# A change to a kernel

A Trainium2 kernel in raw Bass. Each change is traced through the code before it is run; then its result is given, and at the end why.

## The inputs

The reference program's inputs, by name, type and shape:

~~~text
x: float32 [12500, 160]
src: int32 [212500]
dst: int32 [212500]
edge_attr_3: float32 [212500, 3]
edge_attr_4: float32 [212500, 4]
edge_attr_64: float32 [212500, 64]
node_vec1: float32 [12500, 1]
L0_gnn_ln1_w0: float32 [64]
L0_gnn_ln1_b0: float32 [64]
L0_gnn_ln1_w1: float32 [32]
L0_gnn_ln2_w0: float32 [64]
L0_gnn_ln2_b0: float32 [64]
L0_gnn_ln2_w1: float32 [32]
L0_gnn_msrc_ws: float32 [64, 64]
L0_gnn_msrc_wv: float32 [32, 32]
L0_gnn_mdst_ws: float32 [64, 64]
L0_gnn_mdst_bs: float32 [64]
L0_gnn_mdst_wv: float32 [32, 32]
L0_gnn_rw1: float32 [64, 64]
L0_gnn_rb1: float32 [64]
L0_gnn_rg1: float32 [64]
L0_gnn_rbe1: float32 [64]
L0_gnn_rw2: float32 [64, 64]
L0_gnn_rb2: float32 [64]
L0_gnn_rg2: float32 [64]
L0_gnn_rbe2: float32 [64]
L0_gnn_rw3: float32 [64, 224]
L0_gnn_roff: float32 [224]
L0_gnn_lin_ws: float32 [96, 128]
L0_gnn_lin_bs: float32 [128]
L0_gnn_lin_wv: float32 [128, 32]
L0_gnn_alpha_dot: float32 [8, 8]
L0_gnn_proj_ws: float32 [64, 64]
L0_gnn_proj_bs: float32 [64]
L0_gnn_proj_wv: float32 [32, 32]
L0_gnn_f1_ws: float32 [64, 192]
L0_gnn_f1_bs: float32 [192]
L0_gnn_f1_wv: float32 [32, 64]
L0_gnn_f2_ws: float32 [128, 64]
L0_gnn_f2_bs: float32 [64]
L0_gnn_f2_wv: float32 [64, 32]
L1_gnn_lin1_ws: float32 [64, 64]
L1_gnn_lin1_wv: float32 [32, 32]
L1_gnn_fc_w1: float32 [64, 64]
L1_gnn_fc_w2: float32 [64, 224]
L1_gnn_sc_ws: float32 [64, 96]
L1_gnn_sc_wv: float32 [32, 32]
L1_gnn_lin2_ws: float32 [96, 96]
L1_gnn_lin2_wv: float32 [128, 32]
~~~

## The kernel

This version passes the check below. Parts that the changes do not touch are left out, as marked.

~~~python
from contextlib import ExitStack
import numpy as np
import concourse.bass as bass
from concourse import mybir
F32 = mybir.dt.float32
I32 = mybir.dt.int32
BF16 = mybir.dt.bfloat16
ALU = mybir.AluOpType
ACT = mybir.ActivationFunctionType
AX = mybir.AxisListType
P = 128
Q = 32
NODES, EDGES = 12500, 212500
S, V, D = 64, 32, 3
VD = V * D
FEAT = S + VD
HEADS = 8
WN = 2 * S + 3 * V
TILES = -(-EDGES // P)
BLOCKS = -(-NODES // P)
UNIT = 4
ITER = 2 * UNIT
ITERS = -(-(TILES + BLOCKS - 1) // ITER)
STEPS = ITERS * ITER
STEP_COLS = -(-(STEPS + 2 * ITER) // P)
TABLE = STEP_COLS * P
NB = 7
NODE_ITERS = BLOCKS // NB
assert NODE_ITERS * NB == BLOCKS
EPS = 1e-5
BIG = 1e30
# ... lines 32 to 38 stand in the diff
PAIR_STEPS = PAIR_ITERS * PAIR_ITER
PAIR_COLS = -(-(PAIR_STEPS + SLOTS * PAIR_ITER) // P)
PAIR_TABLE = PAIR_COLS * P
TABLES = "natural_log_exp_and_others"
SILU_TABLES = "silu_and_others"
KEYED = HEADS + 1
MSG = FEAT + HEADS
CHAN = 2 * S + VD + V + VD
CONV_ROW = S + 4 * V
REC = 6
AGG_A, AGG_B = S + VD + V + P, 2 * P
AGG = AGG_A + AGG_B
CONV_PLANES = (1, 2, 0, 1)
PLANE_AT = (3, 1, 2)
def bc(ap, axis, n):
    a = ap.unsqueeze(axis)
    shape = list(a.shape)
    shape[axis] = n
    return a.broadcast_to(shape)
# ... lines 58 to 62 left out
    def sb(self, name, shape, dt=F32):
        return self.ctx.enter_context(self.nc.sbuf_tensor(f"{self.tag}_{name}", shape, dt))
# ... lines 65 to 72 left out
class Chain:
    def __init__(self, engine, sem, turn=0, per=0):
        self.engine, self.sem, self.base, self.n, self.per = engine, sem, turn * per, 0, per
# ... lines 76 to 102 left out
def phase_steps(nc, tag, tiles, cols, spare, dst_first, dst_last, step_tile, step_block, step_base):
    with ExitStack() as ctx:
# ... lines 105 to 117 left out
        acc = a.sb("acc", [P, 3, cols])
# ... lines 119 to 123 left out
        with nc.Block() as block:
# ... lines 125 to 139 left out
            def _(dve):
# ... lines 141 to 161 left out
                for col in range(cols):
                    for n, what in enumerate((ones, dshift)):
                        c.link(v.scalar_tensor_tensor(junk[:, n, :], start[:, :], sf[:, col:col + 1], what[:, :],
                                                      ALU.is_le, ALU.mult, accum_out=acc[:, n, col:col + 1]))
                    if spare:
                        c.link(v.scalar_tensor_tensor(junk[:, 0, :], start[:, :], sf1[:, col:col + 1], dshift[:, :],
                                                      ALU.is_le, ALU.mult, accum_out=acc[:, 2, col:col + 1]))
                c.link(v.tensor_scalar(tf[:, 0, :], acc[:, 0, :], -1.0, None, ALU.add))
                c.link(v.tensor_tensor(tf[:, 1, :], acc[:, 1, :], sf[:, :], ALU.add))
                c.link(v.tensor_scalar(tf[:, 1, :], tf[:, 1, :], float(BLOCKS), None, ALU.min))
                c.link(v.tensor_scalar(tf[:, 2, :], tf[:, 1, :], float(P), None, ALU.mult))
                if spare:
                    c.link(v.tensor_tensor(acc[:, 2, :], acc[:, 2, :], sf1[:, :], ALU.add))
                    c.link(v.tensor_scalar(acc[:, 2, :], acc[:, 2, :], float(BLOCKS), None, ALU.min))
# ... lines 176 to 208 left out
        cols = slice(b % 4 * P, b % 4 * P + P)
        t.transpose(banks[0:VD, 2 + b // 4, cols], src[:, b, S:FEAT], ident[:, :])
        last = t.transpose(banks[0:S, b // 4, cols], src[:, b, 0:S], ident[:, :])
    return last
def turned(banks, rows, first):
    for n, cols in enumerate((4 * P, (NB - 4) * P)):
# ... lines 215 to 220 left out
def phase_nodes_in(nc, x, w, src_table, dst_feat):
    with ExitStack() as ctx:
        a = Arena(nc, ctx, "nin")
        banks = a.banks()
# ... lines 225 to 246 left out
        with nc.Block() as block:
# ... lines 248 to 252 left out
            def _(sp):
                n = 0
                for dst, src in ((w_s[:, 0:S], w["msrc_ws"]), (w_s[:, S:], w["mdst_ws"]), (bias[:, :], spread(w["mdst_bs"])),
                                 (g_s[:, :], col_of(w["ln1_w0"])), (b_s[:, :], col_of(w["ln1_b0"]))):
                    sp.dma_start(dst, src).then_inc(weights, 16)
# ... lines 258 to 324 left out
def phase_edges(nc, attention, x_table, esT, src_dst, geometry, step_tile, step_block, step_base, w,
# ... lines 326 to 334 left out
    with ExitStack() as ctx:
        a = Arena(nc, ctx, "att" if attention else "conv")
        banks = a.banks()
        BX, BV, BM, BW, BT, BL = 0, 1, 2, 3, 4, 6
        ident, number = a.sb("ident", [P, P]), a.sb("number", [P, P])
        net = [a.sb(f"net{n}", [P, P]) for n in range(layers)]
        mean = a.sb("mean", [P, P])
        w_last = a.sb("w_last", [P, WN])
# ... lines 343 to 355 left out
        hid = [a.sb(f"hid{n}", [P, UNIT * P]) for n in range(layers)]
        idx = [a.sb(f"idx{h}", [P, UNIT, 2], I32) for h in range(2)]
        geo = [a.sb(f"geo{h}", [P, UNIT, g_cols]) for h in range(2)]
        src = [a.sb(f"src{h}", [P, UNIT, FEAT]) for h in range(2)]
        dstf, rel = a.sb("dstf", [P, UNIT]), a.sb("rel", [P, UNIT])
        valid = a.sb("valid", [P, 2, UNIT])
        onehot = [a.sb(f"onehot{h}", [P, UNIT * P]) for h in range(2)]
# ... lines 363 to 384 left out
        (cleared, ident_ready, zeroed, weights, prepared, tables, prep_chain, es_landed, x_done, v_done, sq_done,
# ... lines 386 to 388 left out
         ea_done, u2_done, r2_done, sl_done, ad_done, post_done, agg_done, acc_done, first_ready, sp_passed, pool_passed) = (sem[n] for n in names)
# ... lines 390 to 398 left out
        with nc.Block() as block:
            @block.sync
            def _(sp):
# ... lines 402 to 442 left out
                def load_es(j):
                    for u in range(ITER):
                        t = tile_of(ITER * j + u)
                        sp.dma_start(es[u // UNIT * S:u // UNIT * S + S, u % UNIT * P:u % UNIT * P + P],
                                     esT[bass.ds(t, 1), :, :].rearrange("a r p -> (a r) p")).then_inc(es_landed, 16)
# ... lines 448 to 459 left out
                def store(k, h):
                    hold(sp, sp_passed, (post_done, k + 1))
                    sp.dma_start(messages[:, bass.ds(UNIT * k, UNIT), :], msg[h][:, :, :]).then_inc(msg_stored[h], 16)
                    sp.dma_start(keyed[:, bass.ds(UNIT * k, UNIT), :], key[h][:, :, :]).then_inc(key_stored[h], 16)
# ... lines 464 to 469 left out
                with sp.Fori(0, ITERS) as i:
                    for h in range(2):
# ... lines 472 to 474 left out
                        load_half(k, h, wait_idx, lambda: hold(sp, sp_passed, (prod_done, k - 1)))
# ... lines 476 to 489 left out
            def _(pool):
# ... lines 491 to 506 left out
                with pool.Fori(0, ITERS) as i:
                    for h in range(2):
# ... lines 509 to 511 left out
                        else:
                            pool.wait_ge(prod_done, k - 1)
# ... lines 514 to 517 left out
            def _(pe):
# ... lines 519 to 529 left out
                def turn_onehot(k, h):
                    pe.wait_ge(oh_done, k + 1)
# ... lines 532 to 560 left out
                def turn_channels(k, h):
                    pe.wait_ge(prod_done, k + 1)
# ... lines 563 to 584 left out
                def aggregate(k, h):
                    pe.wait_ge(post_done, k + 1)
                    pe.wait_ge(acc_done, UNIT * k + 1)
                    for pair, bank in enumerate((BM, BV)):
                        for n in range(2):
                            u = 2 * pair + n
                            last = t.matmul(banks[:, bank, n * mcols:n * mcols + mcols], onehot[h][:, u * P:u * P + P],
                                            msg[h][:, u, :], start=True, stop=True)
                        last.then_inc(agg_done, 1)
# ... lines 594 to 626 left out
            def _(act):
# ... lines 628 to 651 left out
                def onehot_out(k, h):
                    act.wait_ge(ohT_done, k + 1)
                    s.activation(onehotT[:, :], banks[:, BT, :], ACT.Copy).then_inc(oht_done, 1)
# ... lines 655 to 666 left out
                def channels_out(k):
                    for c, rows in enumerate((P, P, VD)):
                        act.wait_ge(bt_done, 3 * k + c + 1)
                        s.activation(chT[0:rows, c, :], banks[0:rows, BT + c % 2, :], ACT.Copy).then_inc(bev_done, 1)
                def scalars_out(k, h, i):
# ... lines 672 to 674 left out
                    for pair in range(2):
                        bank = banks[:, BL + pair, :].rearrange("p (u c) -> p u c", u=2)
                        us = slice(2 * pair, 2 * pair + 2)
                        if attention:
                            s.activation(ea[:, us, :], bank[:, :, OUT_S:OUT_S + S], ACT.Exp, scale=-1.0).then_inc(ea_done, 1)
# ... lines 680 to 719 left out
            def _(dve):
# ... lines 721 to 750 left out
                else:
# ... lines 752 to 761 left out
                    v.memset(sums[:, :, :], 0.0).then_inc(acc_done, 1)
                v.memset(rowsum[:, :, :], 0.0).then_inc(prepared, 1)
                def one_hots(k, h, i):
                    dve.wait_ge(idx_landed[h], 16 * UNIT * (i + 1))
                    v.tensor_copy(dstf[:, :], idx[h][:, :, 1]).then_inc(df_done, 1)
                    dve.wait_ge(df_done, k + 1)
                    v.tensor_tensor(rel[:, :], dstf[:, :], base[:, bass.ds(UNIT * k, UNIT)], ALU.subtract).then_inc(rel_done, 1)
                    dve.wait_ge(rel_done, k + 1)
                    for u in range(UNIT):
                        last = v.tensor_scalar(onehot[h][:, u * P:u * P + P], number[:, :], rel[:, u:u + 1], None, ALU.is_equal)
                    last.then_inc(oh_done, 1)
                    if attention:
                        v.tensor_scalar(valid[:, 0, :], rel[:, :], 0.0, None, ALU.is_ge).then_inc(val_done, 1)
                        dve.wait_ge(val_done, 2 * k + 1)
                        v.scalar_tensor_tensor(valid[:, 1, :], rel[:, :], float(P - 1), valid[:, 0, :],
                                               ALU.is_le, ALU.mult).then_inc(val_done, 1)
                        dve.wait_ge(val_done, 2 * k + 2)
                        v.scalar_tensor_tensor(dkey[h][:, :], dstf[:, :], 1.0, valid[:, 1, :],
                                               ALU.add, ALU.mult).then_inc(key_done, 1)
                        dve.wait_ge(geo_landed[h], 16 * UNIT * (i + 1))
                        v.tensor_tensor(gsq[:, :, :], geo[h][:, :, :], geo[h][:, :, :], ALU.mult).then_inc(gsq_done, 1)
                        dve.wait_ge(gsq_done, 2 * k + 1)
                        v.tensor_reduce(glen[h][:, :], gsq[:, :, :], AX.X, ALU.add).then_inc(gsq_done, 1)
                        dve.wait_ge(gsq_done, 2 * k + 2)
                        v.tensor_scalar(glen[h][:, :], glen[h][:, :], 1e-12, None, ALU.add).then_inc(glen_done, 1)
# ... lines 787 to 797 left out
                def endpoints(k, h, i):
                    dve.wait_ge(src_landed[h], 16 * UNIT * (i + 1))
                    if attention:
# ... lines 801 to 805 left out
                        for pair in range(2):
                            dve.wait_ge(m_done, 2 * k + pair + 1)
                            us = slice(2 * pair, 2 * pair + 2)
                            v.tensor_tensor(m[:, us, :], banks[:, BM, 0:2 * FEAT].rearrange("p (u c) -> p u c", u=2),
                                            src[h][:, us, :], ALU.add).then_inc(madd_done, 1)
# ... lines 811 to 817 left out
                def products(k, h):
                    raw = m if attention else src[h]
                    dve.wait_ge(madd_done, (2 if attention else 1) * (k + 1))
                    dve.wait_ge(yx_done, k + 1)
                    mv = raw[:, :, S:FEAT].rearrange("p u (c d) -> p u c d", d=D)
                    y = yx[h]
                    v.tensor_tensor(p0[:, :, :, :], mv, bc(y[:, :, 0:3], 2, V), ALU.mult).then_inc(p_done, 1)
                    v.tensor_tensor(p1[:, :, :, :], mv, bc(y[:, :, 1:4], 2, V), ALU.mult)
                    v.tensor_tensor(p2[:, :, :, :], mv, bc(y[:, :, 2:5], 2, V), ALU.mult).then_inc(p_done, 1)
                    dve.wait_ge(p_done, 2 * k + 2)
                    v.tensor_reduce(dot[:, :, :], p0[:, :, :, :], AX.X, ALU.add).then_inc(dot_done, 1)
                    dve.wait_ge(dot_done, k + 1)
                    for d in range(D):
                        last = v.tensor_tensor(p0[:, :, :, d], p1[:, :, :, (d + 1) % 3], p2[:, :, :, (d + 2) % 3], ALU.subtract)
                    last.then_inc(cross_done, 1)
                def weigh(k, h):
# ... lines 834 to 846 left out
                    v.tensor_tensor(ch[h][:, :, C5:CHAN].rearrange("p u (c d) -> p u c d", d=D), p0[:, :, :, :],
                                    bc(wS[:, :, 2 * S + 2 * V:WN], 3, D), ALU.mult).then_inc(prod_done, 1)
# ... lines 849 to 851 left out
                def finish(k, h):
                    dve.wait_ge(act_post, k + 1)
                    for pair in range(2):
                        bank = banks[:, BL + pair, :].rearrange("p (u c) -> p u c", u=2)
                        us = slice(2 * pair, 2 * pair + 2)
# ... lines 857 to 861 left out
                    for pair in range(2):
                        bank = banks[:, BL + pair, :].rearrange("p (u c) -> p u c", u=2)
                        us = slice(2 * pair, 2 * pair + 2)
# ... lines 865 to 870 left out
                    for pair in range(2):
                        bank = banks[:, BL + pair, :].rearrange("p (u c) -> p u c", u=2)
                        us = slice(2 * pair, 2 * pair + 2)
# ... lines 874 to 877 left out
                    v.tensor_tensor(ea[:, :, :], ra[:, :, :], bc(adot[:, :], 1, UNIT), ALU.mult).then_inc(ad_done, 1)
# ... lines 879 to 881 left out
                def accumulate(k):
                    bs = [dve.value_load(blocks_sb[0:1, bass.ds(UNIT * k + u, 1)], min_val=0, max_val=BLOCKS)
                          for u in range(UNIT)]
                    for u in range(UNIT):
                        if u % 2 == 0:
                            dve.wait_ge(agg_done, 2 * k + u // 2 + 1)
                        at = sums[:, bass.ds(bs[u], 1), :].rearrange("p a f -> p (a f)")
                        dve.wait_ge(acc_done, UNIT * k + u + 1)
                        v.tensor_tensor(at, at, banks[:, (BM, BV)[u // 2], u % 2 * mcols:u % 2 * mcols + mcols],
                                        ALU.add).then_inc(acc_done, 1)
# ... lines 892 to 934 left out
def phase_softmax(nc, keyed):
    L = STEPS
    with ExitStack() as ctx:
        a = Arena(nc, ctx, "smax")
        banks = a.banks()
# ... lines 940 to 954 left out
        with nc.Block() as block:
# ... lines 956 to 971 left out
            def _(dve):
# ... lines 973 to 978 left out
                for turn in range(2):
# ... lines 980 to 989 left out
                    dve.wait_ge(ends_turned, turn + 1)
# ... lines 991 to 994 left out
                    dve.wait_ge(enter_turned, turn + 1)
# ... lines 996 to 1005 left out
            def _(pe):
                t = nc.tensor
                pe.wait_ge(ident_ready, 1)
                for turn in range(2):
                    pe.wait_ge(ends_ready, turn + 1)
# ... lines 1011 to 1013 left out
                    pe.wait_ge(carried, turn + 1)
# ... lines 1015 to 1021 left out
def phase_attend(nc, messages, keyed, step_block, step_base, sums):
    BANK = 3
    with ExitStack() as ctx:
        a = Arena(nc, ctx, "attend")
        banks = a.banks()
        number = a.sb("number", [P, P])
# ... lines 1028 to 1031 left out
        rel = [a.sb(f"rel{h}", [P, ITER]) for h in range(2)]
        onehot = [a.sb(f"onehot{h}", [P, ITER, P]) for h in range(2)]
        wm = [a.sb(f"wm{h}", [P, ITER, MSG]) for h in range(2)]
        (tables, numbered, rel_done, oh_done, wm_done, agg_done, acc_done, sp_passed) = (a.sem(n) for n in (
# ... lines 1036 to 1038 left out
        with nc.Block() as block:
            @block.sync
            def _(sp):
                sp.dma_start(blocks_sb[:, :], row_of(step_block)).then_inc(tables, 16)
                sp.dma_start(base[:, :], spread(step_base)).then_inc(tables, 16)
                def load(j, h):
                    sp.dma_start(msg[h][:, :, :], messages[:, bass.ds(ITER * j, ITER), :]).then_inc(landed[h], 16)
                    sp.dma_start(kd[h][:, :, :], view[:, bass.ds(ITER * j, ITER), :]).then_inc(landed[h], 16)
# ... lines 1047 to 1054 left out
            def _(pool):
# ... lines 1056 to 1058 left out
                def weigh(j, h, i):
                    pool.wait_ge(landed[h], 32 * (i + 1))
                    if not isinstance(j, int):
                        pool.wait_ge(agg_done, j - 1)
# ... lines 1063 to 1075 left out
            def _(pe):
                t = nc.tensor
                def aggregate(j, h):
                    pe.wait_ge(oh_done, j + 1)
                    pe.wait_ge(wm_done, j + 1)
                    if not isinstance(j, int):
                        pe.wait_ge(acc_done, ITER * (j - 1))
                    for u in range(ITER):
                        last = t.matmul(banks[:, 3 * h + u // BANK, u % BANK * MSG:u % BANK * MSG + MSG],
                                        onehot[h][:, u, :], wm[h][:, u, :], start=True, stop=True)
                    last.then_inc(agg_done, 1)
# ... lines 1087 to 1092 left out
            def _(dve):
                v = nc.vector
                def one_hots(j, h, i):
                    dve.wait_ge(landed[h], 32 * (i + 1))
                    if not isinstance(j, int):
                        dve.wait_ge(agg_done, j - 1)
                    v.scalar_tensor_tensor(rel[h][:, :], kd[h][:, :, HEADS], -1.0, base[:, bass.ds(ITER * j, ITER)],
                                           ALU.add, ALU.subtract).then_inc(rel_done, 1)
                    dve.wait_ge(rel_done, j + 1)
                    for u in range(ITER):
                        last = v.tensor_scalar(onehot[h][:, u, :], number[:, :], rel[h][:, u:u + 1], None, ALU.is_equal)
                    last.then_inc(oh_done, 1)
                def accumulate(j, h):
                    dve.wait_ge(agg_done, j + 1)
                    for u in range(ITER):
                        b = dve.value_load(blocks_sb[0:1, bass.ds(ITER * j + u, 1)], min_val=0, max_val=BLOCKS)
                        at = sums[:, bass.ds(b, 1), :].rearrange("p a f -> p (a f)")
                        dve.wait_ge(acc_done, ITER * j + u + 1)
                        v.tensor_tensor(at, at, banks[:, 3 * h + u // BANK, u % BANK * MSG:u % BANK * MSG + MSG],
                                        ALU.add).then_inc(acc_done, 1)
                dve.wait_ge(tables, 32)
                dve.wait_ge(numbered, 1)
                v.memset(sums[:, :, :], 0.0).then_inc(acc_done, 1)
# ... lines 1116 to 1124 left out
def phase_nodes_mid(nc, x, attr, w, w1, sums, x_mid, src_table):
# ... lines 1126 to 1128 left out
    with ExitStack() as ctx:
        a = Arena(nc, ctx, "mid")
        banks = a.banks()
# ... lines 1132 to 1151 left out
        wait = lambda e, n, i: e.wait_ge(sem[n], i + 1)
        def bank3(first, b, n=FEAT):
            return banks[:, (first + b // 3) % 8, b % 3 * n:b % 3 * n + n]
        def groups(first, per=3):
            for g in range(0, NB, per):
                yield (first + g // per) % 8, g, min(per, NB - g)
        with nc.Block() as block:
# ... lines 1159 to 1165 left out
            def _(sp):
                done = q("weights")
                n = 0
                for dst, src in ((proj_s[:, :], w["proj_ws"]), (proj_b[:, :], spread(w["proj_bs"])),
# ... lines 1170 to 1173 left out
                    sp.dma_start(dst, src).then_inc(done, 16)
# ... lines 1175 to 1194 left out
            def _(dve):
# ... lines 1196 to 1199 left out
                with dve.Fori(0, NODE_ITERS) as i:
# ... lines 1201 to 1205 left out
                    v.tensor_copy(at[:, :], attr_sb[:, bass.ds(i * NB, NB)])
                    for lo, hi in ((0, S), (S, FEAT)):
                        last = v.tensor_tensor(xn[:, :, lo:hi].rearrange("p b (n c) -> p b n c", n=HEADS),
                                               su[:, :, lo:hi].rearrange("p b (n c) -> p b n c", n=HEADS),
                                               bc(den[:, :, :], 3, (hi - lo) // HEADS), ALU.mult)
# ... lines 1211 to 1216 left out
                    c.link(v.tensor_tensor(x1[:, :, 0:S], x1[:, :, 0:S], bc(proj_b[:, :], 1, NB), ALU.add))
# ... lines 1218 to 1226 left out
                    v.tensor_tensor(ff[:, :, 0:F1S], ff[:, :, 0:F1S], bc(at[:, :], 2, F1S), ALU.mult).then_inc(q("ffs_done"), 1)
# ... lines 1228 to 1231 left out
                    for b in range(NB):
                        fv = ff[:, b, F1S:].rearrange("p (c d) -> p c d", d=D)
                        last = v.tensor_tensor(fv, fv, bc(eb[:, b, P:F1S], 2, D), ALU.mult)
                    last.then_inc(q("gated"), 1)
                    wait(dve, "mapped2", i)
                    for bank, b, n in groups(6):
                        last = v.tensor_tensor(cs[:, b:b + n, :], banks[:, bank, 0:n * FEAT].rearrange("p (b f) -> p b f", b=n),
                                               bc(at[:, b:b + n], 2, FEAT), ALU.mult)
                    c.link(last)
                    c.link(v.tensor_tensor(out[:, :, 0:S], bc(f2_b[:, :], 1, NB), bc(at[:, :], 2, S), ALU.mult))
# ... lines 1242 to 1246 left out
                    v.tensor_tensor(out[:, :, :], cs[:, :, :], bc(stat[:, 0, :], 2, FEAT), ALU.mult).then_inc(q("xl_done"), 1)
                    wait(dve, "mapped3", i)
                    for bank, b, n in groups(4, 2):
                        last = v.tensor_tensor(ho[:, b:b + n, :], banks[:, bank, 0:n * CONV_ROW].rearrange("p (b f) -> p b f", b=n),
                                               bc(at[:, b:b + n], 2, CONV_ROW), ALU.mult)
# ... lines 1252 to 1254 left out
            def _(act):
                s = nc.scalar
                s.preload_act_table_set(TABLES)
                def copy_out(turned_sem, out_sem, i):
                    wait(act, turned_sem, i)
                    for p, cols in turned(banks, S, 0):
                        s.activation(sT[0:S, cols], p, ACT.Copy)
                    for p, cols in turned(banks, VD, 2):
                        last = s.activation(vT[:, cols], p, ACT.Copy)
                    last.then_inc(q(out_sem), 1)
                act.wait_ge(q("weights"), 16 * W)
                with act.Fori(0, NODE_ITERS) as i:
# ... lines 1267 to 1279 left out
                    for first, dst, rows in ((0, sT, P), (2, vT, VD), (4, v2T, VD)):
                        for p, cols in turned(banks, rows, first):
                            last = s.activation(dst[0:rows, cols], p, ACT.Copy)
# ... lines 1283 to 1288 left out
            def _(pe):
# ... lines 1290 to 1292 left out
                def two_maps(first, per, n, ws, wv, out_sem, done_sem, i):
                    wait(pe, out_sem, i)
                    for b in range(NB):
                        p = banks[:, first + b // per, b % per * n:b % per * n + n]
                        cols = slice(b * P, b * P + P)
# ... lines 1298 to 1300 left out
                with pe.Fori(0, NODE_ITERS) as i:
# ... lines 1302 to 1307 left out
                    for b in range(NB):
                        p = banks[:, (4 + b) % 8, :]
                        cols = slice(b * P, b * P + P)
# ... lines 1311 to 1314 left out
                    for first, lo, hi in ((0, 0, P), (2, F1S, F1S + VD), (4, F1S + VD, F1S + 2 * VD)):
                        for b in range(NB):
                            last = t.transpose(banks[0:hi - lo, first + b // 4, b % 4 * P:b % 4 * P + P], ff[:, b, lo:hi], ident[:, :])
                    last.then_inc(q("turned3"), 1)
                    wait(pe, "out3", i)
                    for b in range(NB):
                        p = bank3(6, b)
                        cols = slice(b * P, b * P + P)
# ... lines 1323 to 1328 left out
                    two_maps(4, 2, CONV_ROW, l1_s, l1_v, "out4", "mapped3", i)
def phase_conv(nc, x_table, record, step_tile, step_block, step_base, w1, agg):
    T = 2 * PAIR_ITER
    BX, BW, BA = 0, 1, 3
    O_5, O_A, O_P = 0, 2 * V, S + 4 * V
    O_1, O_3, O_S2 = O_P, O_P + S, O_P + S + VD
    with ExitStack() as ctx:
        a = Arena(nc, ctx, "conv")
        banks = a.banks()
        number = a.sb("number", [P, P])
        net, w_last = a.sb("net", [P, P]), a.sb("w_last", [P, WN])
        tiles_sb, blocks_sb = a.sb("tiles_sb", [1, PAIR_TABLE], I32), a.sb("blocks_sb", [1, PAIR_TABLE], I32)
        base, keep = a.sb("base", [P, PAIR_TABLE]), a.sb("keep", [P, PAIR_TABLE])
# ... lines 1342 to 1350 stand in the diff
        (zeroed, numbered, tables, weights, scaled_w, prep, x_done, hid_done, w_done, prod_done, agg_done, acc_done,
         oh_done, soh_done, src0_done, dot_done, dst_done, rel_done, p_done, half_done, sp_passed, pool_passed) = (
            a.sem(n) for n in ("zeroed", "numbered", "tables", "weights", "scaled_w", "prep", "x_done", "hid_done",
                               "w_done", "prod_done", "agg_done", "acc_done", "oh_done", "soh_done", "src0_done",
                               "dot_done", "dst_done", "rel_done", "p_done", "half_done", "sp_passed",
                               "pool_passed"))
        dirs, dir_done = a.sb("dirs", [P, T, D]), a.sem("dir_done")
        stored = [a.sem(f"stored{r}") for r in range(RING)]
        rec_landed = [a.sem(f"rec_landed{q}") for q in range(SLOTS)]
        src_landed = [a.sem(f"src_landed{q}") for q in range(SLOTS)]
        es = [q[:, :, 0:P] for q in pair]
        geo = [q[:, :, P:P + 2 * REC].rearrange("p s (u c) -> p s u c", u=2)[:, :, :, 2:REC] for q in pair]
        ends = [q[:, :, P:P + 2 * REC].bitcast(I32).rearrange("p s (u c) -> p s u c", u=2)[:, :, :, 0:2] for q in pair]
        rows = agg.rearrange("(b p) f -> b p f", p=P)
        W = 2 * (1 + 4)
        def turn_of(i, j):
            return i * (BODY // SLOTS) + j // SLOTS
        with nc.Block() as block:
            @block.sync
            def _(sp):
# ... lines 1371 to 1377 left out
                for h in range(2):
                    r = slice(h * S, h * S + S)
                    sp.dma_start(net[r, r], w1["fc_w1"]).then_inc(weights, 16)
                    sp.dma_start(w_last[r, 0:S], fc2[:, S:2 * S]).then_inc(weights, 16)
                    sp.dma_start(w_last[r, S:2 * S], fc2[:, 0:S]).then_inc(weights, 16)
                    sp.dma_start(w_last[r, 2 * S:2 * S + V], fc2[:, 2 * S:2 * S + V]).then_inc(weights, 16)
                    sp.dma_start(w_last[r, 2 * S + V:WN], fc2[:, 2 * S + V:WN]).then_inc(weights, 16)
                sp.wait_ge(tables, 48)
                def load(it, q):
                    _, ts = nc.values_load_multi_w_load_instructions(
                        tiles_sb[0:1, bass.ds(PAIR_ITER * it, PAIR_ITER)], (mybir.EngineType.SP,), min_val=0, max_val=PAIRS - 1)
                    for n in range(PAIR_ITER):
                        sp.dma_start(pair[q][:, n, :], record[bass.ds(ts[n], 1), :, :].rearrange("a p c -> (a p) c"))\
                            .then_inc(rec_landed[q], 16)
                for q in range(SLOTS):
                    load(q, q)
                with sp.Fori(0, PAIR_ITERS // BODY) as i:
                    for j in range(BODY):
                        it, q = BODY * i + j, j % SLOTS
                        hold(sp, sp_passed, (x_done, it + 1), (soh_done, it + 1), (src0_done, it + 1), (dot_done, it + 1),
                             (src_landed[q], 16 * T * (turn_of(i, j) + 1)))
                        load(it + SLOTS, q)
                        _, bs = nc.values_load_multi_w_load_instructions(
                            blocks_sb[0:1, bass.ds(PAIR_ITER * it, PAIR_ITER)], (mybir.EngineType.SP,), min_val=0, max_val=BLOCKS + RING - 1)
                        for n in range(PAIR_ITER):
                            g = PAIR_ITER * it + n
                            hold(sp, sp_passed, (stored[n], 16 * (it + 1)))
                            hold(sp, sp_passed, (acc_done, 4 + 2 * (g + 1)))
                            sp.dma_start(rows[bass.ds(bs[n], 1), :, :].rearrange("a p f -> (a p) f"), acc[n][:, :])\
                                .then_inc(stored[n], 16)
                for q in range(SLOTS):
                    sp.wait_ge(rec_landed[q], 16 * PAIR_ITER * (PAIR_ITERS // SLOTS + 1))
# ... lines 1410 to 1412 left out
            def _(pool):
                g = nc.gpsimd
                g.iota(number[:, :], pattern=[[1, P]], base=0, channel_multiplier=0,
                       allow_small_or_imprecise_dtypes=True).then_inc(numbered, 1)
                g.memset(net[:, :], 0.0).then_inc(zeroed, 1)
                def gather(q, turn):
                    hold(pool, pool_passed, (rec_landed[q], 16 * PAIR_ITER * (turn + 1)))
                    for u in range(T):
                        g.indirect_dma_start(out=src[q][:, u, 0, :], out_offset=None, in_=x_table[:, :],
                                             in_offset=bass.IndirectOffsetOnAxis(ap=ends[q][:, u // 2, u % 2, 0:1], axis=0))\
# ... lines 1423 to 1425 left out
                with pool.Fori(0, PAIR_ITERS // BODY) as i:
                    for j in range(BODY):
                        it = BODY * i + j
                        pool.wait_ge(prod_done, PAIR_ITER * it + 1)
                        gather((j + AHEAD) % SLOTS, turn_of(i, j + AHEAD))
                for q in range(SLOTS):
                    pool.wait_ge(src_landed[q], 16 * T * (PAIR_ITERS // SLOTS + (q < AHEAD)))
            @block.tensor
            def _(pe):
                t = nc.tensor
                def net_map(it, q, turn):
                    pe.wait_ge(rec_landed[q], 16 * PAIR_ITER * (turn + 1))
                    if not isinstance(it, int):
                        pe.wait_ge(hid_done, it)
# ... lines 1440 to 1451 stand in the diff
                    pe.wait_ge(soh_done, it + 1)
# ... lines 1453 to 1468 stand in the diff
                pe.wait_ge(scaled_w, 1)
                net_map(0, 0, 0)
                edge_weights(0, 0, 0, 0)
                with pe.Fori(0, PAIR_ITERS // BODY) as i:
                    for j in range(BODY):
                        it, h = BODY * i + j, j % 2
                        net_map(it + 1, (j + 1) % SLOTS, turn_of(i, j + 1))
                        for n in range(PAIR_ITER):
                            g = PAIR_ITER * it + n
                            if n < PAIR_ITER - 1:
# ... lines 1479 to 1485 stand in the diff
                s.preload_act_table_set(SILU_TABLES)
                def hidden(it, h):
# ... lines 1488 to 1500 stand in the diff
                    act.wait_ge(src_landed[q], 16 * T * (turn + 1))
                    for u in range(T):
                        last = s.activation(src[q][:, u, 1, 0:FEAT], src[q][:, u, 0, 0:FEAT], ACT.Copy,
                                            scale=geo[q][:, u // 2, u % 2, 0:1])
                    last.then_inc(src0_done, 1)
# ... lines 1506 to 1537 stand in the diff
                    v.tensor_tensor(p0[:, :, :, :], src[q][:, :, 0, S:FEAT].rearrange("p u (d c) -> p u d c", d=D),
                                    bc(dirs[:, :, :], 3, V), ALU.mult).then_inc(p_done, 1)
                    dve.wait_ge(p_done, it + 1)
# ... lines 1541 to 1555 stand in the diff
                                    bc(w[:, :, 2 * S:2 * S + V], 2, D),
                                    x[:, :, 1, S:FEAT].rearrange("p u (d c) -> p u d c", d=D), ALU.mult)
                    w5 = bc(w[:, :, 2 * S + 2 * V:WN], 2, 2)
                    for k in range(2):
                        v.tensor_tensor(out[:, :, 4 * V * k:4 * V * k + 2 * V].rearrange("p u (d c) -> p u d c", d=2), w5,
                                        x[:, :, 0, S + 2 * V * k:S + 2 * V * k + 2 * V].rearrange("p u (d c) -> p u d c", d=2),
# ... lines 1562 to 1571 stand in the diff
                                               ALU.mult, ALU.add).then_inc(acc_done, 1)
                dve.sem_inc(prod_done, 1)
                dve.wait_ge(tables, 48)
                v.tensor_tensor(keep[:, 1:], base[:, 1:], base[:, 0:PAIR_TABLE - 1], ALU.is_equal)
                v.memset(keep[:, 0:1], 0.0).then_inc(prep, 1)
                v.memset(acc[RING - 1][:, :], 0.0).then_inc(acc_done, 4)
                dve.wait_ge(weights, 16 * W)
                f = float(S) ** -0.5
                v.tensor_scalar(net[:, :], net[:, :], f, None, ALU.mult)
                v.tensor_scalar(w_last[:, 0:2 * S + V], w_last[:, 0:2 * S + V], f, None, ALU.mult)
                v.tensor_scalar(w_last[:, 2 * S + V:2 * S + 2 * V], w_last[:, 2 * S + V:2 * S + 2 * V], f * 3.0 ** -0.5, None, ALU.mult)
                v.tensor_scalar(w_last[:, 2 * S + 2 * V:WN], w_last[:, 2 * S + 2 * V:WN], f * 2.0 ** -0.5, None, ALU.mult)\
                    .then_inc(scaled_w, 1)
# ... lines 1585 to 1607 stand in the diff
    PARTS = -(-ROW // P)
    WIDTH = [min(P, ROW - k * P) for k in range(PARTS)]
    FIRST = [0, 0, S + V, S + V, 0, S + V]
    with ExitStack() as ctx:
        a = Arena(nc, ctx, "out")
        banks = a.banks()
        ident = a.sb("ident", [P, P])
        big = [a.sb(f"big{k}", [P, M]) for k in range(PARTS)]
        attr_sb = a.sb("attr_sb", [P, BLOCKS])
        row = [a.sb(f"row{h}", [P, NB, ROW]) for h in range(2)]
        yb = [a.sb(f"yb{h}", [P, NB, FEAT]) for h in range(2)]
        cs, sq, x1 = (a.sb(n, [P, NB, FEAT]) for n in ("cs", "sq", "x1"))
        pre, eb = a.sb("pre", [P, NB, M]), a.sb("eb", [P, NB, S + V])
        at = a.sb("at", [P, NB])
        mu, stat, log = a.sb("mu", [P, NB]), a.sb("stat", [P, 2, NB]), a.sb("log", [P, 2, NB])
        turnedT = a.sb("turnedT", [P, PARTS, NB * P])
        names = ("cleared ident_ready zeroed weights scaled chain achain turned_pe turned_sb mapped pre_done exped "
# ... lines 1625 to 1627 left out
        wait = lambda e, n, i: e.wait_ge(sem[n], i + 1)
# ... lines 1629 to 1632 left out
        with nc.Block() as block:
# ... lines 1634 to 1640 left out
            def _(sp):
                done = q("weights")
                def put(at, w, c=None):
                    n = w.shape[0]
                    while n:
                        k, r = at // P, at % P
                        m = min(n, P - r)
                        cols = slice(0, S + V) if c is None else slice(S + V + c, M, D)
# ... lines 1649 to 1687 left out
            def _(pe):
                t = nc.tensor
                def turn(i, h, turn_no):
# ... lines 1691 to 1708 left out
                pe.wait_ge(q("scaled"), 1)
                turn(0, 0, 0)
                with pe.Fori(0, NODE_ITERS // 2 - 1) as i:
                    maps(2 * i)
                    turn(2 * i + 1, 1, i)
                    maps(2 * i + 1)
                    turn(2 * i + 2, 0, i + 1)
                maps(NODE_ITERS - 2)
                turn(NODE_ITERS - 1, 1, NODE_ITERS // 2 - 1)
                maps(NODE_ITERS - 1)
            @block.scalar
            def _(act):
                s = nc.scalar
                s.preload_act_table_set(TABLES)
                def turned_out(i, parts):
                    for c in parts:
                        act.wait_ge(q("turned_pe"), PARTS * i + c + 1)
                        for p, cols in turned(banks, WIDTH[c], c % 2 * 2):
                            last = s.activation(turnedT[0:WIDTH[c], c, cols], p, ACT.Copy)
# ... lines 1728 to 1749 left out
            def _(dve):
# ... lines 1751 to 1758 left out
                v.tensor_scalar(big[5][0:VD, :], big[5][0:VD, :], g_v, None, ALU.mult).then_inc(q("scaled"), 1)
                dve.sem_inc(q("pre_done"), 1)
                def finish(i, h, turn_no):
# ... lines 1762 to 1779 left out
                    v.tensor_tensor(yb[h][:, :, :], cs[:, :, :], bc(stat[:, 0, :], 2, FEAT), ALU.mult).then_inc(q("y_done"), 1)
# ... lines 1781 to 1817 left out
def kernel(**inputs):
# ... lines 1819 to 1826 left out
    src, dst = padded(inputs["src"], E), padded(inputs["dst"], E, NODES)
# ... lines 1828 to 1853 left out
~~~

## The check

Each version is built for the chip and then run in the instruction-level simulator with its race detector on. The run must end, and the outputs must be finite and agree with the reference within bounds. A version can fail by a data race, a semaphore race, a deadlock, NaN or inf, wrong values, a read of memory that it has not written, or a refusal by the build. The simulator fills memory that was never written with NaN and refuses most reads of bytes that still belong to an earlier tile.

## Change 1, to the kernel above

~~~diff
--- before.py
+++ after.py
@@ -32,7 +32,7 @@
 PAIRS = -(-TILES // 2)
 PAIR_ITER = 4
 RING = 4
-SLOTS = 4
+SLOTS = 3
 AHEAD = 2
 BODY = 2 * SLOTS
 PAIR_ITERS = BODY * (-(-(PAIRS + BLOCKS - 1) // (BODY * PAIR_ITER)))
@@ -1342,9 +1342,9 @@
         hid = [a.sb(f"hid{h}", [P, PAIR_ITER * P]) for h in range(2)]
         pair = [a.sb(f"pair{q}", [P, PAIR_ITER, P + 2 * REC]) for q in range(SLOTS)]
         src = [a.sb(f"src{q}", [P, T, 2, CONV_ROW]) for q in range(SLOTS)]
-        dstf, rel, keep4 = a.sb("dstf", [P, T]), a.sb("rel", [P, T]), [a.sb(f"keep4{h}", [P, PAIR_ITER]) for h in range(2)]
-        onehot = [a.sb(f"onehot{h}", [P, T, P]) for h in range(2)]
-        scaled = [a.sb(f"scaled{h}", [P, T, D, P]) for h in range(2)]
+        dstf, rel, keep4 = a.sb("dstf", [P, T]), a.sb("rel", [P, T]), [a.sb(f"keep4{q}", [P, PAIR_ITER]) for q in range(SLOTS)]
+        onehot = [a.sb(f"onehot{q}", [P, T, P]) for q in range(SLOTS)]
+        scaled = [a.sb(f"scaled{q}", [P, T, D, P]) for q in range(SLOTS)]
         p0, dot = a.sb("p0", [P, T, D, V]), [a.sb(f"dot{h}", [P, T, V]) for h in range(2)]
         prod = [a.sb(f"prod{h}", [P, 2, O_S2 + V]) for h in range(2)]
         acc = [a.sb(f"acc{r}", [P, AGG]) for r in range(RING)]
@@ -1440,12 +1440,13 @@
                     t.matmul(banks[:, BX, :], net[:, :], es[q], start=True, stop=True).then_inc(x_done, 1)
                 def edge_weights(g, h, n, it):
                     pe.wait_ge(hid_done, it + 1)
-                    pe.wait_ge(prod_done, g + 1)
-                    cols = slice(n * P, n * P + P)
-                    t.matmul(banks[:, BW, 0:WN], hid[h][0:S, cols], w_last[0:S, :], start=True, stop=True)
-                    t.matmul(banks[:, BW + 1, 0:WN], hid[h][S:P, cols], w_last[S:P, :], start=True, stop=True)\
+                    if not isinstance(g, int):
+                        pe.wait_ge(prod_done, g)
+                    cols, side = slice(n * P, n * P + P), slice(n % 2 * WN, n % 2 * WN + WN)
+                    t.matmul(banks[:, BW, side], hid[h][0:S, cols], w_last[0:S, :], start=True, stop=True)
+                    t.matmul(banks[:, BW + 1, side], hid[h][S:P, cols], w_last[S:P, :], start=True, stop=True)\
                         .then_inc(w_done, 1)
-                def aggregate(g, h, n, it):
+                def aggregate(g, q, n, it):
                     first, second = BA + 2 * (n % 2), BA + 2 * (n % 2) + 1
                     pe.wait_ge(prod_done, g + 2)
                     pe.wait_ge(oh_done, it + 1)
@@ -1453,16 +1454,16 @@
                     pe.wait_ge(acc_done, 2 * g + 2)
                     for u in range(2):
                         p = prod[n % 2][:, u, :]
-                        t.matmul(banks[:, first, 0:AGG_A - P], onehot[h][:, 2 * n + u, :], p[:, O_P:O_S2 + V],
+                        t.matmul(banks[:, first, 0:AGG_A - P], onehot[q][:, 2 * n + u, :], p[:, O_P:O_S2 + V],
                                  start=u == 0, stop=False, skip_group_check=True)
-                        last = t.matmul(banks[:, first, AGG_A - P:AGG_A], scaled[h][:, 2 * n + u, 0, :], p[:, 0:P],
+                        last = t.matmul(banks[:, first, AGG_A - P:AGG_A], scaled[q][:, 2 * n + u, 0, :], p[:, 0:P],
                                         start=False, stop=u == 1, skip_group_check=True)
                     last.then_inc(agg_done, 1)
                     for u in range(2):
                         p = prod[n % 2][:, u, :]
-                        t.matmul(banks[:, second, 0:P], scaled[h][:, 2 * n + u, 1, :], p[:, V:V + P],
+                        t.matmul(banks[:, second, 0:P], scaled[q][:, 2 * n + u, 1, :], p[:, V:V + P],
                                  start=u == 0, stop=False, skip_group_check=True)
-                        last = t.matmul(banks[:, second, P:2 * P], scaled[h][:, 2 * n + u, 2, :], p[:, 2 * V:2 * V + P],
+                        last = t.matmul(banks[:, second, P:2 * P], scaled[q][:, 2 * n + u, 2, :], p[:, 2 * V:2 * V + P],
                                         start=False, stop=u == 1, skip_group_check=True)
                     last.then_inc(agg_done, 1)
                 pe.sem_inc(agg_done, 2)
@@ -1479,7 +1480,7 @@
                                 edge_weights(g + 1, h, n + 1, it)
                             else:
                                 edge_weights(g + 1, 1 - h, 0, it + 1)
-                            aggregate(g, h, n, it)
+                            aggregate(g, j % SLOTS, n, it)
             @block.scalar
             def _(act):
                 s = nc.scalar
@@ -1488,13 +1489,12 @@
                     act.wait_ge(x_done, it + 1)
                     s.activation(hid[h][:, :], banks[:, BX, :], ACT.Silu).then_inc(hid_done, 1)
                 def scale_onehots(it, q):
-                    h = q % 2
                     act.wait_ge(oh_done, it + 1)
                     if not isinstance(it, int):
-                        act.wait_ge(agg_done, 2 + 2 * PAIR_ITER * (it - 1))
+                        act.wait_ge(agg_done, 2 + 2 * PAIR_ITER * (it - SLOTS + 1))
                     for u in range(T):
                         for d in range(D):
-                            last = s.activation(scaled[h][:, u, d, :], onehot[h][:, u, :], ACT.Copy,
+                            last = s.activation(scaled[q][:, u, d, :], onehot[q][:, u, :], ACT.Copy,
                                                 scale=geo[q][:, u // 2, u % 2, PLANE_AT[d]:PLANE_AT[d] + 1])
                     last.then_inc(soh_done, 1)
                 def scale_sources(it, q, turn):
@@ -1506,32 +1506,33 @@
                 hidden(0, 0)
                 scale_onehots(0, 0)
                 scale_sources(0, 0, 0)
+                scale_onehots(1, 1)
                 with act.Fori(0, PAIR_ITERS // BODY) as i:
                     for j in range(BODY):
-                        it, h, coming = BODY * i + j, j % 2, (j + 1) % SLOTS
-                        hidden(it + 1, 1 - h)
-                        scale_onehots(it + 1, coming)
-                        scale_sources(it + 1, coming, turn_of(i, j + 1))
+                        it = BODY * i + j
+                        hidden(it + 1, (j + 1) % 2)
+                        scale_sources(it + 1, (j + 1) % SLOTS, turn_of(i, j + 1))
+                        scale_onehots(it + 2, (j + 2) % SLOTS)
             @block.vector
             def _(dve):
                 v = nc.vector
                 def one_hots(it, q, turn):
-                    h = q % 2
                     dve.wait_ge(rec_landed[q], 16 * PAIR_ITER * (turn + 1))
                     if not isinstance(it, int):
-                        dve.wait_ge(agg_done, 2 + 2 * PAIR_ITER * (it - 1))
-                        dve.wait_ge(soh_done, it)
-                        dve.wait_ge(acc_done, 4 + 2 * PAIR_ITER * (it - 1))
-                    v.tensor_copy(keep4[h][:, :], keep[:, bass.ds(PAIR_ITER * it, PAIR_ITER)])
+                        dve.wait_ge(agg_done, 2 + 2 * PAIR_ITER * (it - SLOTS + 1))
+                        dve.wait_ge(acc_done, 4 + 2 * PAIR_ITER * (it - SLOTS + 1))
+                        dve.wait_ge(oh_done, it)
+                    elif it > 0:
+                        dve.wait_ge(oh_done, it)
+                    v.tensor_copy(keep4[q][:, :], keep[:, bass.ds(PAIR_ITER * it, PAIR_ITER)])
                     v.tensor_copy(dstf[:, :].rearrange("p (s u) -> p s u", u=2), ends[q][:, :, :, 1]).then_inc(dst_done, 1)
                     dve.wait_ge(dst_done, it + 1)
                     v.tensor_tensor(rel[:, :].rearrange("p (s u) -> p s u", u=2), dstf[:, :].rearrange("p (s u) -> p s u", u=2),
                                     bc(base[:, bass.ds(PAIR_ITER * it, PAIR_ITER)], 2, 2), ALU.subtract).then_inc(rel_done, 1)
                     dve.wait_ge(rel_done, it + 1)
-                    v.tensor_tensor(onehot[h][:, :, :], bc(number[:, :], 1, T), bc(rel[:, :], 2, P), ALU.is_equal)\
+                    v.tensor_tensor(onehot[q][:, :, :], bc(number[:, :], 1, T), bc(rel[:, :], 2, P), ALU.is_equal)\
                         .then_inc(oh_done, 1)
-                def dots(it, q, turn):
-                    h = q % 2
+                def dots(it, q, h, turn):
                     dve.wait_ge(src_landed[q], 16 * T * (turn + 1))
                     v.tensor_copy(dirs[:, :, :].rearrange("p (s u) c -> p s u c", u=2), geo[q][:, :, :, 1:1 + D]).then_inc(dir_done, 1)
                     dve.wait_ge(dir_done, it + 1)
@@ -1541,15 +1542,14 @@
                     v.tensor_tensor(dot[h][:, :, :], p0[:, :, 0, :], p0[:, :, 1, :], ALU.add).then_inc(half_done, 1)
                     dve.wait_ge(half_done, it + 1)
                     v.tensor_tensor(dot[h][:, :, :], dot[h][:, :, :], p0[:, :, 2, :], ALU.add).then_inc(dot_done, 1)
-                def products(g, q, n, it):
-                    h = q % 2
+                def products(g, q, h, n, it):
                     dve.wait_ge(w_done, g + 1)
                     if not isinstance(g, int):
                         dve.wait_ge(agg_done, 2 + 2 * (g - 1))
                     dve.wait_ge(src0_done, it + 1)
                     dve.wait_ge(dot_done, it + 1)
                     us = slice(2 * n, 2 * n + 2)
-                    w, x, out = banks[:, BW:BW + 2, :], src[q][:, us, :, :], prod[n % 2]
+                    w, x, out = banks[:, BW:BW + 2, n % 2 * WN:n % 2 * WN + WN], src[q][:, us, :, :], prod[n % 2]
                     v.tensor_tensor(out[:, :, O_A:O_A + 2 * P].rearrange("p u (k c) -> p u k c", k=2)[:, :, :, 0:S],
                                     w[:, :, 0:2 * S].rearrange("p u (k c) -> p u k c", k=2), x[:, :, :, 0:S], ALU.mult)
                     v.tensor_tensor(out[:, :, O_3:O_3 + VD].rearrange("p u (d c) -> p u d c", d=D),
@@ -1562,10 +1562,10 @@
                                         ALU.mult)
                     v.tensor_tensor(out[:, :, O_S2:O_S2 + V], w[:, :, 2 * S + V:2 * S + 2 * V], dot[h][:, us, :], ALU.mult)\
                         .then_inc(prod_done, 1)
-                def accumulate(g, h, n, it):
+                def accumulate(g, q, n, it):
                     dve.wait_ge(stored[n], 16 * (it + 1))
                     dve.wait_ge(acc_done, 4 + 2 * g)
-                    old, new, k = acc[(n - 1) % RING], acc[n], keep4[h][:, n:n + 1]
+                    old, new, k = acc[(n - 1) % RING], acc[n], keep4[q][:, n:n + 1]
                     for part, (lo, hi) in enumerate(((0, AGG_A), (AGG_A, AGG))):
                         dve.wait_ge(agg_done, 2 + 2 * g + part + 1)
                         v.scalar_tensor_tensor(new[:, lo:hi], old[:, lo:hi], k, banks[:, BA + 2 * (n % 2) + part, 0:hi - lo],
@@ -1585,23 +1585,24 @@
                 dve.wait_ge(prep, 1)
                 dve.wait_ge(numbered, 1)
                 one_hots(0, 0, 0)
-                dots(0, 0, 0)
-                products(0, 0, 0, 0)
+                dots(0, 0, 0, 0)
+                products(0, 0, 0, 0, 0)
+                one_hots(1, 1, 0)
                 with dve.Fori(0, PAIR_ITERS // BODY) as i:
                     for j in range(BODY):
-                        it, h, q = BODY * i + j, j % 2, j % SLOTS
+                        it, q, h = BODY * i + j, j % SLOTS, j % 2
                         coming, turn = (j + 1) % SLOTS, turn_of(i, j + 1)
                         for n in range(PAIR_ITER):
                             g = PAIR_ITER * it + n
                             if n < PAIR_ITER - 1:
-                                products(g + 1, q, n + 1, it)
+                                products(g + 1, q, h, n + 1, it)
                             else:
-                                products(g + 1, coming, 0, it + 1)
+                                products(g + 1, coming, 1 - h, 0, it + 1)
                             if n == 0:
-                                one_hots(it + 1, coming, turn)
-                            accumulate(g, h, n, it)
+                                one_hots(it + 2, (j + 2) % SLOTS, turn_of(i, j + 2))
                             if n == 2:
-                                dots(it + 1, coming, turn)
+                                dots(it + 1, coming, 1 - h, turn)
+                            accumulate(g, q, n, it)
 def phase_nodes_out(nc, x_mid, attr, w1, agg, y):
     M = S + V + VD
     ROW = AGG + FEAT
~~~

### Trace

1. The hunks, in order.
- `SLOTS` 4 to 3, so `BODY` = 6 and `PAIR_ITERS` = 6·ceil(928/24) = 234, with `PAIRS` = 831 and `BLOCKS` = 98.
- `keep4`, `onehot`, `scaled` become three buffers indexed by `q`; `pair` and `src` drop to three.
- `edge_weights`: the wait on `prod_done` goes from `g + 1` to `g`, skipped for an int `g`; the output moves to `side`, columns `n % 2 * WN` onward, of banks `BW` = 1 and `BW + 1` = 2.
- `aggregate` reads `onehot[q]` and `scaled[q]`, and is called with `j % SLOTS`.
- `scale_onehots` waits on `agg_done` with `it - SLOTS + 1`, runs two iterations ahead, and gains a prologue call `(1, 1)`.
- `one_hots` gets new `agg_done` and `acc_done` waits, loses the `soh_done` wait, gains an `oh_done` wait, and runs two ahead with a prologue call.
- `dots` and `products` take `h` as an argument; `products` reads the `n % 2` side of banks 1 and 2.
- `accumulate` uses `keep4[q]`; `dots` moves before `accumulate` at `n == 2`.

2. Sizes. `WN` = 128 + 96 = 224, so two sides take 448 columns, within a 512-column fp32 bank. SBUF per partition: `onehot` +4096 B, `scaled` +12288 B, `keep4` +16 B, `src` −12288 B (8·2·192·4), `pair` −2240 B; net +1872 B. `PAIR_STEPS` = 936, and `PAIR_COLS` = ceil(948/128) = 8 as before (ceil(944/128)). The furthest table read, `one_hots(235)`, ends at column 944 of 1024.

3. Counting `prod_done`. `dve.sem_inc(prod_done, 1)` seeds it, and each `products(g)` adds 1 on its last instruction, so the value is g + 2 after `products(g)`. The old wait in `edge_weights(g)`, `prod_done >= g + 1`, meant `products(g - 1)` had finished reading banks 1 and 2. The new wait, `prod_done >= g`, means only that `products(g - 2)` has finished.

4. Are the bytes safe? `edge_weights(g)` writes side `n % 2`, last read by `products(g - 2)`; `PAIR_ITER` = 4 is even, so `n % 2` equals `g % 2` across iterations. The new wait covers that reader. The bytes overwritten are free.

5. Is the bank safe? First trip, g = 0. The PE prologue runs `edge_weights(0, 0, 0, 0)`, writing columns 0:224 of banks 1 and 2, and `w_done` becomes 1. VectorE passes `dve.wait_ge(w_done, 1)` in `products(0, ...)` and reads `banks[:, 1:3, 0:224]` on all 128 partitions over five `tensor_tensor` instructions. PE enters the loop: `net_map(1, 1, 0)` waits for `rec_landed[1] >= 64` and `hid_done >= 1`, then `edge_weights(1, h, 1, 0)` waits for `hid_done >= 1` and `prod_done >= 1`. The seed already meets the second. PE writes columns 224:448 of banks 1 and 2, 128 partitions each (`hid[h][0:S, cols]` has 128 columns). No wait ties that write to the reads of `products(0)`.

6. A middle trip, g = 401. PE's preceding call is `aggregate(399)`, which waits for `prod_done >= 401`, that is `products(399)` done. `edge_weights(401)` waits for the same value. VectorE's next work includes `products(400)`, released by `w_done >= 401` and `agg_done >= 800`. So `products(400)` reads side 0 of banks 1 and 2 while `edge_weights(401)` writes side 1, with no semaphore between them. The last trip, `edge_weights(936)` against `products(935)`, has the same form. The Trainium skill, PSUM — Partial Sum Buffer, states that a TensorE write and a VectorE read on one bank and quadrant collide even on disjoint columns, and that PSUM must be guarded by bank, not by address. All four quadrants are shared here, so every step holds an unordered pair on one bank.

7. The dropped `soh_done` wait. `one_hots(it)` overwrites `onehot[q]`, read by `scale_onehots(it - 3)` on ScalarE. Its wait `agg_done >= 2 + 8(it - 2)` means every `aggregate` up to g = 4(it − 2) − 1, the end of iteration it − 3, has finished. Those waited on `soh_done >= it - 2`, so the ScalarE read is ordered through PE. For it = 2 the wait is `agg_done >= 2`, met by `pe.sem_inc(agg_done, 2)`, and slot 2 is fresh. `scale_onehots(it)` has the same wait for `scaled[q]`. `keep4[q]` is covered by `acc_done >= 4 + 8(it - 2)`, the end of `accumulate` for iteration it − 3. `rel` is covered by `oh_done >= it`, and `dstf` by the earlier `rel_done` wait.

8. Slots of `pair` and `src` with three buffers. `load(it + 3, q)` holds on `x_done`, `soh_done`, `src0_done`, `dot_done` at `it + 1` and on `src_landed[q]`; `soh_done >= it + 1` implies `one_hots(it)` read `ends[q]`. The gather at iteration `it` fills slot (it + 2) % 3, which held iteration it − 1. It waits for `prod_done >= 4·it + 1`, so `products(4·it − 1)`, the last of iteration it − 1, is done, and that call waited on `src0_done` and `dot_done`. For it = 5: slot 1, `turn_of(0, 7)` = 2, iteration 7 = 3·2 + 1, consistent.

9. Can the deeper lookahead deadlock? At iteration `it`, `n == 0`, `one_hots(it + 2)` needs the load of it + 2, which SP issues at its iteration it − 1. Before that SP needs the stores of it − 2, `soh_done >= it` and `dot_done >= it`, all produced earlier. ScalarE's order is `hidden(it + 1)`, `scale_sources(it + 1)`, `scale_onehots(it + 2)`; the first needs `net_map(it + 1)`, which needs `hid_done >= it + 1` from the previous trip. VectorE reaches `one_hots(it + 2)` after `products(4·it + 1)`, which needs `src0_done >= it + 1` from ScalarE's trip it − 1. No cycle forms. At the end, `one_hots(235)` has turn 78 and waits for 64·79; loads run to iteration 236, giving 79 per slot.

10. The moved `dots(it + 1)` at `n == 2` writes `dot[1 - h]`, last read by `products(4·it − 1)`. A later `accumulate` waited on `agg_done` from an `aggregate` that waited on `prod_done`, which orders it. `BODY` = 6 is even, so `h` alternates across loop trips. `products(4·it + 4)` follows it and waits on `dot_done >= it + 2`.

11. Weighing. The slot, semaphore and space checks close on printed lines. The pair in steps 5 and 6 does not: a PE write to banks 1 and 2 is unordered against VectorE's reads of the other columns of those banks, from the first trip and on every schedule. The forecast is a PSUM bank conflict, first between `edge_weights(1)` and `products(0)`. The residual chance of a pass is a detector that tracks only bytes.

Verdict before the run: it fails with a data race (chance of passing: 10 in 100).

### Result

The version failed with a data race.

~~~text
PsumBankConflict: PSUM bank conflict (core 0): DVE READ(conv_banks) and the earlier PE WRITE(conv_banks) both use PSUM bank 1, partitions 0-31, and nothing orders them: the earlier instruction is PE instruction #24187 and engine DVE is only synchronized with PE instructions through #24185.
Prior Instruction I-5751 :  PE Matmult wait:S[conv_prod_done]>=R[PE_tmp_5748] out=[dt.float32@conv_banks_set+736:[[4096, 128], [1, 224]]] in=[dt.float32@conv_w_last_set:[[224, 64], [1, 224]], dt.float32@conv_hid0_set+128:[[512, 64], [1, 128]]] start_tensor_calc=True stop_tensor_calc=True tile_size=(64, 128) tile_position=(0, 0) 
Current Instruction I-6715 : DVE TensorTensor wait:S[conv_dot_done]>=1 out=[dt.float32@conv_prod0_set+64:[[768, 128], [384, 2], [128, 2], [1, 64]]] in=[dt.float32@conv_banks_set+512:[[4096, 128], [512, 2], [1, 128]], dt.float32@conv_src0_set:[[3072, 128], [192, 4], [1, 64]]] op=AluOpType.mult 
~~~

## Trying a fix

Step 5 found it: I-5751 is `edge_weights(1)`, writing from float 736 = 512 + 224 in bank 1; I-6715 is `products(0)`, reading from float 512. PE instruction #24187 lies past #24185. Restoring `prod_done >= g + 1` orders them; four side banks would make nine.

~~~diff
--- before.py
+++ after.py
@@ -1441,6 +1441,5 @@
                 def edge_weights(g, h, n, it):
                     pe.wait_ge(hid_done, it + 1)
-                    if not isinstance(g, int):
-                        pe.wait_ge(prod_done, g)
+                    pe.wait_ge(prod_done, g + 1)
                     cols, side = slice(n * P, n * P + P), slice(n % 2 * WN, n % 2 * WN + WN)
                     t.matmul(banks[:, BW, side], hid[h][0:S, cols], w_last[0:S, :], start=True, stop=True)
~~~

After the seed, `prod_done >= g + 1` means `products(g - 1)` has finished, so no read of banks 1 and 2 is open when `edge_weights(g)` writes; `w_done` orders the other way. `edge_weights(g + 1)` then waits for `products(g)`, whose `agg_done` count needs only `aggregate(g - 2)`, so no cycle forms. Slots and lookahead stay. The remaining risk is a fault in the three-slot ring or moved `dots` that the first stop hid; the recounted waits cover those. Chance of passing: 90 in 100.

The patched version passed the check.

The run confirms that `prod_done >= g + 1` cures the fault in the simulator (not run on a chip); the patch adds no more order than the bank rule asks. It gives up the overlap of `edge_weights(g)` with `products(g - 1)` that the change sought. The two column sides stay but no longer let PE run ahead. Three slots and the deeper lookahead stay. The pass shows no fault hidden behind the first.

## Why change 1 failed

The rule comes from the Trainium skill, PSUM — Partial Sum Buffer: two engines on one bank and quadrant collide even at disjoint columns, so the guard is by bank. A chip would be harmed too: where the accesses overlap in time, that page reports a hardware error and wrong data for the reader (not run here). Before the change, `pe.wait_ge(prod_done, g + 1)` protected banks 1 and 2.

The trace in hindsight. Step 5 decided it, and step 6 gave the bank rule. Step 5's count of five `tensor_tensor` instructions holds: 1 + 1 + 2 + 1 = 5. Two side claims are false, and neither touches the verdict. Step 2 calls `one_hots(235)` the furthest table read, but `load(it + SLOTS, q)` reaches iteration 236 and reads `tiles_sb` to column 948, still within 1024. Step 6 calls `aggregate(399)` the call before `edge_weights(401)`, but `net_map(101)` stands between them; its waits on `rec_landed` and `hid_done` do not order `products(400)`. Step 8 rested on left-out prologue gathers and the left-out `src_landed` increment. The result settles step 11's doubt: the detector tracks banks, not only bytes. The patched version keeps three slots, the deeper lookahead and the moved `dots`, which supports steps 7 to 10 in the simulator only.

To carry over. When a change double-buffers a matmul output by splitting one PSUM bank into column halves and relaxes the producer's wait by one step, check whether the PE write of step g + 1 is ordered against the other engine's read of step g. Disjoint columns in the same bank and quadrant do not make the pair safe.
